# Per-tile expert lookup for the feed-forward stage: packed codes in SBUF, one code per four tiles, read on three engines

A Trainium2 kernel in raw Bass, reviewed for correctness before it was run.

## The reference

~~~python
import numpy as np
import jax
import jax.numpy as jnp
def _softmax(x, axis=-1):
    return jax.nn.softmax(x, axis=axis)
def _gelu(x):
    return jax.nn.gelu(x, approximate=True)
def _silu(x):
    return jax.nn.silu(x)
def _sigmoid(x):
    return jax.nn.sigmoid(x)
def _layernorm(x, axis=-1, eps=1e-05):
    m = jnp.mean(x, axis=axis, keepdims=True)
    v = jnp.var(x, axis=axis, keepdims=True)
    return (x - m) / jnp.sqrt(v + eps)
def _scatter_add(tgt, idx, src, axis=0):
    return tgt.at[idx].add(src)
def _segment_sum(src, seg, n):
    return jax.ops.segment_sum(src, seg, n)
kernel_name = 'mk_vit_tower_cls_d1_tok_img768_r4_be69f2'
def setup_inputs(seed: int=0):
    np.random.seed(seed)
    _w = jnp.asarray
    def _rec_inputs():
        import jax
        import jax.numpy as jnp
        _rk = jax.random.key(seed)
        x = -0.00016672 + 0.999947 * jax.random.normal(jax.random.fold_in(_rk, 1), (128, 3, 224, 224), jnp.float32)
        cls_tok = 0.02 * jax.random.normal(jax.random.fold_in(_rk, 5), (1, 1, 192), jnp.float32)
        return (x, cls_tok)
    x, cls_tok = _rec_inputs()
    def _L0_tok_setup():
        import jax, jax.numpy as jnp
        import numpy as np
        B, C, H, W = (64, 3, 96, 96)
        PS = 16
        PATCH_DIM = C * PS * PS
        EMBED_DIM = 192
        def patchify(x):
            b, c, h, w = x.shape
            n_p = h // PS
            p = x.reshape(b, c, n_p, PS, n_p, PS)
            p = p.transpose(0, 1, 2, 4, 3, 5)
            p = p.reshape(b, c, n_p * n_p, PS * PS)
            p = p.transpose(0, 2, 1, 3)
            return p.reshape(b, n_p * n_p, c * PS * PS)
        key = jax.random.key(seed)
        k1, k2, k3 = jax.random.split(key, 3)
        x = jax.random.normal(k1, (B, C, H, W), dtype=jnp.float32)
        scale = 1.0 / np.sqrt(PATCH_DIM)
        W_proj = jax.random.uniform(k2, (EMBED_DIM, PATCH_DIM), dtype=jnp.float32, minval=-scale, maxval=scale)
        b_proj = jax.random.uniform(k3, (EMBED_DIM,), dtype=jnp.float32, minval=-scale, maxval=scale)
        return {'x': x, 'W_proj': W_proj, 'b_proj': b_proj}
    _L0_tok_all = _L0_tok_setup()
    _L0_tok_in = {k: v for k, v in _L0_tok_all.items() if k in ('W_proj', 'b_proj')}
    del _L0_tok_all
    def _L0_attn_setup():
        import jax, jax.numpy as jnp
        import numpy as np
        SEQ_LEN = 1024
        EMB = 3
        FILTER_ORDER = 16
        CH = 192
        BATCH = 16
        SHIFT = 0.0
        MODULATE = True
        USE_BIAS = True
        FAST_DECAY_PCT = 0.3
        SLOW_DECAY_PCT = 1.5
        TARGET = 0.01
        def _pos_emb(L):
            t = jnp.linspace(0.0, 1.0, L)
            bands = (EMB - 1) // 2
            t_rescaled = jnp.linspace(0.0, float(L - 1), L)
            w = 2.0 * jnp.pi * t_rescaled / L
            f = jnp.linspace(0.0001, float(max(bands - 1, 0)), bands)
            z_c = jnp.exp(-1j * f[None, :] * w[:, None])
            z = jnp.concatenate([t[:, None], jnp.real(z_c), jnp.imag(z_c)], axis=-1)
            return (z.astype(jnp.float32), t.astype(jnp.float32))
        def _implicit_filter(L, w1, b1, w2, b2, w3, b3, freq, deltas_abs):
            z, t = _pos_emb(L)
            h = jnp.sin(freq * (z @ w1.T + b1))
            h = jnp.sin(freq * (h @ w2.T + b2))
            h = h @ w3.T + b3
            if MODULATE:
                decay = jnp.exp(-t[:, None] * deltas_abs[None, :])
                h = h * (decay + SHIFT)
            return h
        def fft_conv(u, k):
            seqlen = u.shape[-2]
            fft_size = 2 * seqlen
            u_f = jnp.fft.rfft(u.astype(jnp.float32), n=fft_size, axis=-2)
            k_f = jnp.fft.rfft(k.astype(jnp.float32), n=fft_size, axis=-2) / fft_size
            y = jnp.fft.irfft(u_f * k_f, n=fft_size, axis=-2)[..., :seqlen, :]
            return y.astype(u.dtype)
        key = jax.random.key(seed)
        ks = jax.random.split(key, 8)
        u = jax.random.normal(ks[0], (BATCH, SEQ_LEN, CH), dtype=jnp.float32)
        w1 = jax.random.normal(ks[1], (FILTER_ORDER, EMB), dtype=jnp.float32) * 0.5
        b1 = jax.random.normal(ks[2], (FILTER_ORDER,), dtype=jnp.float32) * 0.1
        w2 = jax.random.normal(ks[3], (FILTER_ORDER, FILTER_ORDER), dtype=jnp.float32) * 0.25
        b2 = jax.random.normal(ks[4], (FILTER_ORDER,), dtype=jnp.float32) * 0.1
        w3 = jax.random.normal(ks[5], (CH, FILTER_ORDER), dtype=jnp.float32) * 0.25
        b3 = jax.random.normal(ks[6], (CH,), dtype=jnp.float32) * 0.1
        freq = jnp.ones((FILTER_ORDER,), dtype=jnp.float32)
        max_decay = np.log(TARGET) / FAST_DECAY_PCT
        min_decay = np.log(TARGET) / SLOW_DECAY_PCT
        deltas_abs = jnp.abs(jnp.linspace(min_decay, max_decay, CH)).astype(jnp.float32)
        bias = jax.random.normal(ks[7], (CH,), dtype=jnp.float32)
        return {'u': u, 'w1': w1, 'b1': b1, 'w2': w2, 'b2': b2, 'w3': w3, 'b3': b3, 'freq': freq, 'deltas_abs': deltas_abs, 'bias': bias}
    _L0_attn_all = _L0_attn_setup()
    _L0_attn_in = {k: v for k, v in _L0_attn_all.items() if k in ('w1', 'b1', 'w2', 'b2', 'w3', 'b3', 'freq', 'deltas_abs', 'bias')}
    del _L0_attn_all
    def _L0_ffn_setup():
        import jax, jax.numpy as jnp
        import numpy as np
        B, T, E = (2, 256, 192)
        H = 768
        N_EXP = 4
        key = jax.random.key(seed)
        ks = jax.random.split(key, 8)
        s_e = 1.0 / np.sqrt(E)
        s_h = 1.0 / np.sqrt(H)
        return {'x': jax.random.normal(ks[0], (B, T, E), dtype=jnp.float32), 'Wg': jax.random.uniform(ks[1], (E, N_EXP), minval=-s_e, maxval=s_e, dtype=jnp.float32), 'bg': jax.random.uniform(ks[2], (N_EXP,), minval=-s_e, maxval=s_e, dtype=jnp.float32), 'W1': jax.random.uniform(ks[3], (N_EXP, E, H), minval=-s_e, maxval=s_e, dtype=jnp.float32), 'b1': jax.random.uniform(ks[4], (N_EXP, H), minval=-s_e, maxval=s_e, dtype=jnp.float32), 'W2': jax.random.uniform(ks[5], (N_EXP, H, E), minval=-s_h, maxval=s_h, dtype=jnp.float32), 'b2': jax.random.uniform(ks[6], (N_EXP, E), minval=-s_h, maxval=s_h, dtype=jnp.float32)}
    _L0_ffn_all = _L0_ffn_setup()
    _L0_ffn_in = {k: v for k, v in _L0_ffn_all.items() if k in ('Wg', 'bg', 'W1', 'b1', 'W2', 'b2')}
    del _L0_ffn_all
    return {'x': x, 'cls_tok': cls_tok, 'L0_tok_W_proj': _L0_tok_in['W_proj'], 'L0_tok_b_proj': _L0_tok_in['b_proj'], 'L0_attn_w1': _L0_attn_in['w1'], 'L0_attn_b1': _L0_attn_in['b1'], 'L0_attn_w2': _L0_attn_in['w2'], 'L0_attn_b2': _L0_attn_in['b2'], 'L0_attn_w3': _L0_attn_in['w3'], 'L0_attn_b3': _L0_attn_in['b3'], 'L0_attn_freq': _L0_attn_in['freq'], 'L0_attn_deltas_abs': _L0_attn_in['deltas_abs'], 'L0_attn_bias': _L0_attn_in['bias'], 'L0_ffn_Wg': _L0_ffn_in['Wg'], 'L0_ffn_bg': _L0_ffn_in['bg'], 'L0_ffn_W1': _L0_ffn_in['W1'], 'L0_ffn_b1': _L0_ffn_in['b1'], 'L0_ffn_W2': _L0_ffn_in['W2'], 'L0_ffn_b2': _L0_ffn_in['b2']}
def reference(x, cls_tok, L0_tok_W_proj, L0_tok_b_proj, L0_attn_w1, L0_attn_b1, L0_attn_w2, L0_attn_b2, L0_attn_w3, L0_attn_b3, L0_attn_freq, L0_attn_deltas_abs, L0_attn_bias, L0_ffn_Wg, L0_ffn_bg, L0_ffn_W1, L0_ffn_b1, L0_ffn_W2, L0_ffn_b2):
    import jax
    import jax.numpy as jnp
    def _L0_tok_ref(x, W_proj, b_proj):
        import jax, jax.numpy as jnp
        import numpy as np
        B, C, H, W = (64, 3, 96, 96)
        PS = 16
        PATCH_DIM = C * PS * PS
        EMBED_DIM = 192
        def patchify(x):
            b, c, h, w = x.shape
            n_p = h // PS
            p = x.reshape(b, c, n_p, PS, n_p, PS)
            p = p.transpose(0, 1, 2, 4, 3, 5)
            p = p.reshape(b, c, n_p * n_p, PS * PS)
            p = p.transpose(0, 2, 1, 3)
            return p.reshape(b, n_p * n_p, c * PS * PS)
        patches = patchify(x)
        return jnp.einsum('bnd,ed->bne', patches, W_proj) + b_proj
    def _L0_attn_ref(u, w1, b1, w2, b2, w3, b3, freq, deltas_abs, bias):
        import jax, jax.numpy as jnp
        import numpy as np
        SEQ_LEN = 1024
        EMB = 3
        FILTER_ORDER = 16
        CH = 192
        BATCH = 16
        SHIFT = 0.0
        MODULATE = True
        USE_BIAS = True
        FAST_DECAY_PCT = 0.3
        SLOW_DECAY_PCT = 1.5
        TARGET = 0.01
        def _pos_emb(L):
            t = jnp.linspace(0.0, 1.0, L)
            bands = (EMB - 1) // 2
            t_rescaled = jnp.linspace(0.0, float(L - 1), L)
            w = 2.0 * jnp.pi * t_rescaled / L
            f = jnp.linspace(0.0001, float(max(bands - 1, 0)), bands)
            z_c = jnp.exp(-1j * f[None, :] * w[:, None])
            z = jnp.concatenate([t[:, None], jnp.real(z_c), jnp.imag(z_c)], axis=-1)
            return (z.astype(jnp.float32), t.astype(jnp.float32))
        def _implicit_filter(L, w1, b1, w2, b2, w3, b3, freq, deltas_abs):
            z, t = _pos_emb(L)
            h = jnp.sin(freq * (z @ w1.T + b1))
            h = jnp.sin(freq * (h @ w2.T + b2))
            h = h @ w3.T + b3
            if MODULATE:
                decay = jnp.exp(-t[:, None] * deltas_abs[None, :])
                h = h * (decay + SHIFT)
            return h
        def fft_conv(u, k):
            seqlen = u.shape[-2]
            fft_size = 2 * seqlen
            u_f = jnp.fft.rfft(u.astype(jnp.float32), n=fft_size, axis=-2)
            k_f = jnp.fft.rfft(k.astype(jnp.float32), n=fft_size, axis=-2) / fft_size
            y = jnp.fft.irfft(u_f * k_f, n=fft_size, axis=-2)[..., :seqlen, :]
            return y.astype(u.dtype)
        L = u.shape[-2]
        k = _implicit_filter(L, w1, b1, w2, b2, w3, b3, freq, deltas_abs)
        y = fft_conv(u, k)
        if USE_BIAS:
            y = y + u * bias
        return y
    def _L0_ffn_ref(x, Wg, bg, W1, b1, W2, b2):
        import jax, jax.numpy as jnp
        import numpy as np
        B, T, E = (2, 256, 192)
        H = 768
        N_EXP = 4
        gate_logits = jnp.einsum('bte,en->btn', x, Wg) + bg
        top = jnp.argmax(gate_logits, axis=-1)
        h = jax.nn.gelu(jnp.einsum('bte,neh->nbth', x, W1) + b1[:, None, None, :], approximate=False)
        y = jnp.einsum('nbth,nhe->nbte', h, W2) + b2[:, None, None, :]
        onehot = jax.nn.one_hot(top, N_EXP, dtype=x.dtype)
        out = jnp.einsum('nbte,btn->bte', y, onehot)
        return out
    h = _L0_tok_ref(x, L0_tok_W_proj, L0_tok_b_proj)
    h = jnp.concatenate([jnp.broadcast_to(cls_tok, (h.shape[0], 1, h.shape[2])), h], axis=1)
    h = h + _L0_attn_ref(_layernorm(h, axis=-1), L0_attn_w1, L0_attn_b1, L0_attn_w2, L0_attn_b2, L0_attn_w3, L0_attn_b3, L0_attn_freq, L0_attn_deltas_abs, L0_attn_bias)
    h = h + _L0_ffn_ref(_layernorm(h, axis=-1), L0_ffn_Wg, L0_ffn_bg, L0_ffn_W1, L0_ffn_b1, L0_ffn_W2, L0_ffn_b2)
    return h
_drawn_inputs = setup_inputs
def setup_inputs(seed=0):
    import zlib
    import numpy as np
    out = dict(_drawn_inputs(seed))
    spreads = {'L0_attn_freq': (1.0, 0.6)}
    factors = {'L0_attn_w1': 18.589,
     'L0_attn_b1': 26.782,
     'L0_attn_w2': 47.408,
     'L0_attn_b2': 65.865,
     'L0_attn_w3': 16.861,
     'L0_attn_b3': 53.464,
     'L0_attn_deltas_abs': 200.0,
     'L0_ffn_b1': 4.427,
     'L0_ffn_b2': 3.041}
    for name, (base, spread) in spreads.items():
        noise = np.random.default_rng([zlib.crc32(name.encode()), seed]).standard_normal(out[name].shape)
        drawn = base * np.exp(spread * noise) if base else spread * noise
        out[name] = jnp.asarray(drawn.astype(out[name].dtype))
    for name, factor in factors.items():
        out[name] = (out[name] * factor).astype(out[name].dtype)
    return out
~~~

## The kernel before

This version passed the check below.

Parts that the change does not touch are left out, as marked.

~~~python
from contextlib import ExitStack
import math
import concourse.bass as bass
from concourse import mybir
P = 128
F32 = mybir.dt.float32
F16 = mybir.dt.float16
I32 = mybir.dt.int32
ALU = mybir.AluOpType
ACT = mybir.ActivationFunctionType
AX_X = mybir.AxisListType.X
B, IC, IMG = 128, 3, 224
PS = 16
G = IMG // PS
L = 1 + G * G
D = 192
E = 4
HID = 768
FO = 16
EPS = 1e-5
KC = IC * PS * PS // P
ROWS = 8
CHUNK = ROWS * IMG
HALF = G // 2
HT = HALF * P
CG = 4
NCG = D // CG
L1 = L - P
PADDED = P - 1 + L
SKEW_SLOTS = 4
ROW = 196
STAT0, STAT1, TOKEN = 192, 193, 194
TS = 256
NB = HID // P
WAVES = (74, 123)
TG = 4
PB = 2 * D // P
AHEAD = 6
WSCALE = 64.0
LOW = 64
NOWHERE = 1 << 20
MAGIC = 1.5 * 2.0 ** 23
WAVE_TILES = tuple((n * P + E * (TS - 1)) // TS for n in WAVES)
NT = sum(WAVE_TILES)
W1F = E * HID
W2F = E * NB * D
WF = 2 * W1F + W2F
SEND, SEND_FIRST = 4, 6
assert SEND_FIRST + SEND * WAVE_TILES[0] >= 2 * WAVE_TILES[1]
assert sum(WAVES) == L and WAVE_TILES[0] % 4 == 0 and TG % 2 == 0
def vit_block(nc, x, cls_tok, wprojT, b_proj, zT, trow, fw1T, fw2T, fw3T, fcols, f3cols,
              w_gate, b_gate, w1, b1c, w2, b2, ident_d, triu_d, tokno_d, padno_d, tileno_d, out):
    kpad = nc.dram_tensor("kpad", (D, PADDED), F32).ap()
    wsplit = nc.dram_tensor("wsplit", (P, 2 * WF), F16).ap()
    rows = nc.dram_tensor("rows", (NT * TS, ROW), F32).ap()
    out_rows = out.rearrange("b t c -> (b t) c")
    x_chunks = x.rearrange("b c (r y) w -> b c r (y w)", y=ROWS)
    with ExitStack() as whole:
        def sem(name):
            return whole.enter_context(nc.semaphore(name))
        def sb(stack, name, shape, dt=F32):
            return stack.enter_context(nc.sbuf_tensor(name, shape, dt))
        H = sb(whole, "H", [P, L, ROW])
# ... lines 64 to 70 left out
def stage_a(nc, sem, sb, H, Hflat, ident, x_chunks, cls_tok, wprojT, b_proj, zT, trow, fw1T, fw2T, fw3T,
            fcols, f3cols, w1, w2, ident_d, kpad, wsplit):
    with ExitStack() as st:
# ... lines 74 to 79 left out
        tp = [st.enter_context(nc.psum_tensor(f"tp{i}", [P, 1024], F32)) for i in range(2)]
        acc = st.enter_context(nc.psum_tensor("acc", [P, 8, 256], F32))
# ... lines 82 to 106 left out
 sem(s) for s in ("turned", "high", "low", "half_acc", "bn_done", "stats_done"))
# ... lines 108 to 229 left out
        def _(dve):
# ... lines 231 to 258 left out
            dve.wait_ge(f_dve, nd[0])
            f_step(dve.tensor_scalar(kp[:, :, P - 1:PADDED], kp[:, :, P - 1:PADDED], 1.0 / (2 * L), None, ALU.mult))
            f_step(dve.tensor_tensor(kp[:, :, P - 1], kp[:, :, P - 1], f3[:, 4:6], ALU.add))
            dve.wait_ge(wsp_hi, 2)
            dve.scalar_tensor_tensor(w_hl[:, 1, :], w_raw, WSCALE, w_hl[:, 0, :], ALU.mult,
                                     ALU.subtract).then_inc(wsp_lo, 1)
            def pairs(v):
                return v.rearrange("p t (h s) -> p t h s", h=2)[:, :, :, 1:3]
            dve.wait_ge(cls_in, 16)
            dve.bn_stats(bn[:, 0, :], H[:, 0, 0:D]).then_inc(bn_done, 1)
# ... lines 269 to 274 left out
            def tokens_out(hn, t0):
                for i0, i1, c in ((0, 4, 1), (4, HALF, 2)):
                    dve.wait_ge(half_acc, 2 * KC * (hn + 1) - 2 + c)
                    dve.scalar_tensor_tensor(
                        H[:, bass.ds(t0 + i0, i1 - i0), 0:D], acc[:, i0:i1, 0:D], 1 / WSCALE,
                        bp[:, :].rearrange("p (o e) -> p o e", o=1).to_broadcast([P, i1 - i0, D]),
                        ALU.mult, ALU.add).then_inc(half_out[c - 1], 1)
            def statistics(hn, i0, i1):
                waits(dve, (cls_in, 16), (half_out[0], hn + 1), (half_out[1], hn + 1),
                      (stats_done, (len(SHARE) - 1) * hn + SHARE.index(i0) + 1))
                for i in range(i0, i1):
                    dve.bn_stats(bn[:, i, :], H[:, bass.ds(1 + HALF * hn + i, 1), 0:D].rearrange("p o c -> p (o c)")
                                 ).then_inc(bn_done, 1)
                dve.wait_ge(bn_done, HALF * hn + i1 + 1)
                dve.tensor_copy(H[:, bass.ds(1 + HALF * hn + i0, i1 - i0), D:D + 4], pairs(bn[:, i0:i1, :])
                                ).then_inc(stats_done, 1)
            SHARE = (0, 2, 3, 5, 6, 7)
            def half_steps(half, hn, first=False, last=False):
                q0 = KC * hn
                for k in range(1, KC):
                    low_part(half * KC + k, q0 + k)
                    if not first:
                        statistics(hn - 1, SHARE[k - 1], SHARE[k])
                if not last:
                    low_part(half * KC + KC, q0 + KC)
                tokens_out(hn, 1 + HALF * hn)
            low_part(0, 0)
            half_steps(0, 0, first=True)
            half_steps(1, 1)
            for g0, g1 in ((1, 3), (3, G - 1)):
# ... lines 305 to 315 left out
        @block.gpsimd
        def _(pool):
            def order(n, gy, q):
                waits(pool, (consts_in, 16 * 10), (chunk_in[n % KC], 16 * (gy + 1)), (turned, q - 1))
                dst, src = patches(n, 1)
                pool.tensor_copy(dst, src).then_inc(ordered[1], 1)
            order(0, 0, 0)
            order(1, 0, 1)
            pool.wait_ge(f_dve, 20)
            pool.dma_start(kpad.rearrange("(h p) l -> p h l", h=2), kp).then_inc(kpad_out, 16)
            for n in range(2, 2 * KC):
                order(n, 0, n)
            with pool.Fori(1, G) as gy:
                for n in range(2 * KC):
                    order(n, gy, 2 * KC * gy + n)
            pool.wait_ge(kpad_out, 16)
def stage_b(nc, sem, sb, H, ident, kpad):
    with ExitStack() as st:
# ... lines 334 to 342 left out
        tp0 = st.enter_context(nc.psum_tensor("tp0b", [P, 2, 512], F32))
        tp1 = st.enter_context(nc.psum_tensor("tp1b", [L1, 2, 512], F32))
        yps = st.enter_context(nc.psum_tensor("yps", [P, 2, CG, 256], F32))
# ... lines 346 to 350 left out
        def skew_dma(sp, g, s):
            src = kpad[bass.ds(CG * g, CG), 0:L]
            src = bass.AP(src.tensor, src.offset, [[1, P], [PADDED, CG], [1, L]])
            sp.dma_start(skew[:, s, :, :], src).then_inc(skew_in[s], 16)
        @block.sync
        def _(sp):
            for s in range(SKEW_SLOTS):
                skew_dma(sp, s, s)
            with sp.Fori(1, NCG // SKEW_SLOTS) as it:
                for s in range(SKEW_SLOTS):
                    g = it * SKEW_SLOTS + s
                    sp.wait_ge(conv, g - SKEW_SLOTS + 1)
                    skew_dma(sp, g, s)
        @block.vector
        def _(dve):
# ... lines 366 to 371 left out
            step(dve.tensor_tensor(m1[:, :], m_even, m_odd, ALU.add))
            step(dve.tensor_scalar(m1[:, :], m1[:, :], 0.5, None, ALU.mult))
            step(dve.tensor_tensor(t1[:, :], m_even, m_odd, ALU.subtract))
            step(dve.scalar_tensor_tensor(t1[:, :], t1[:, :], 0.25 * D, t1[:, :], ALU.mult, ALU.mult))
# ... lines 376 to 390 left out
            def add(g, s):
                dve.wait_ge(conv, g + 1)
                h = Hc[:, bass.ds(CG * g, CG), :]
                dve.tensor_tensor(h, yps[:, s, :, 0:L], h, ALU.add).then_inc(added, 1)
            scale(0, 0)
            scale(1, 1)
            with dve.Fori(0, NCG // 2 - 1) as it:
                for s in range(2):
                    scale(2 * it + s + 2, s)
                    add(2 * it + s, s)
            for s in range(2):
                add(NCG - 2 + s, s)
            dve.wait_ge(added, NCG)
        @block.gpsimd
        def _(pool):
            pool.wait_ge(ln1, 2)
            def centre(g, s):
                wait(pool, normed, g - 1)
                pool.tensor_tensor(dif[:, s, :, :], Hc[:, bass.ds(CG * g, CG), :],
                                   m1[:, :].rearrange("p (o t) -> p o t", o=1).to_broadcast([P, CG, L]),
                                   ALU.subtract).then_inc(centred, 1)
            centre(0, 0)
            centre(1, 1)
            with pool.Fori(1, NCG // 2) as it:
                for s in range(2):
                    centre(2 * it + s, s)
        @block.scalar
        def _(act):
# ... lines 419 to 426 left out
            evacuate(1, 1)
            with act.Fori(1, NCG // 2) as it:
                for s in range(2):
                    evacuate(2 * it + s, s)
        @block.tensor
        def _(pe):
            def turn(g, s):
# ... lines 434 to 438 left out
                mm.then_inc(turned, 1)
            def convolve(g, s, slot, uses):
                pe.wait_ge(evac0, 2 * g + 2)
                pe.wait_ge(skew_in[slot], 16 * uses)
                wait(pe, added, g - 1)
                for c in range(CG):
# ... lines 445 to 453 left out
            for s in range(SKEW_SLOTS):
                convolve(s, s % 2, s, 1)
                turn(s + 2, s % 2)
            with pe.Fori(1, NCG // SKEW_SLOTS - 1) as it:
                for s in range(SKEW_SLOTS):
                    g = it * SKEW_SLOTS + s
                    convolve(g, s % 2, s, it + 1)
                    turn(g + 2, s % 2)
            for s in range(SKEW_SLOTS):
# ... lines 463 to 466 left out
GROUPS = tuple((n + TG - 1) // TG for n in WAVES)
def gate_groups(eng, w, group):
    g0, g1 = sum(GROUPS[:w]), sum(GROUPS[:w + 1])
    def tokens(g):
        return 0 if g >= g1 else TG if g < g1 - 1 else WAVES[w] - TG * (GROUPS[w] - 1)
    pairs = (g1 - g0 - 4) // 2
    for g in range(g0, g0 + 2):
        group(g, g % 2, tokens(g), tokens(g + 1))
    with eng.Fori(1, pairs + 1) as it:
        for j in range(2):
            group(2 * it + g0 + j, (g0 + j) % 2, TG, TG)
    for g in range(g0 + 2 + 2 * pairs, g1):
        group(g, g % 2, tokens(g), tokens(g + 1))
def tile_loop(eng, tile):
    for i in range(4):
        tile(i, i, 0, first=i == 0)
    with eng.Fori(1, NT // 4 - 1) as it:
        for r in range(4):
            tile(4 * it + r, r, it)
    for i in range(4 * (NT // 4 - 1), NT):
        tile(i, i % 4, i // 4, last=i == NT - 1)
def waits(eng, constant, *counts):
    counts = [(sem, value if isinstance(value, int) else eng.to_reg(value)) for sem, value in counts]
    eng.wait_ge(*constant)
    for sem, value in counts:
        wait(eng, sem, value)
def wait(eng, sem, value):
    if isinstance(value, int) and value <= 0:
        return
    eng.wait_ge(sem, value)
def stage_c(nc, sem, sb, H, Hflat, ident, w_gate, b_gate, b1c, b2, triu_d, tokno_d, padno_d, tileno_d,
            wsplit, rows, out_rows):
    with ExitStack() as st:
        w1s = sb(st, "w1s", [P, 2, 2 * W1F], F16)
        b1s = sb(st, "b1s", [P, E * NB])
        b2s = sb(st, "b2s", [P, E, D])
        dest = [sb(st, f"dest{w}", [P, n], I32) for w, n in enumerate(WAVES)]
        paddest = [sb(st, f"paddest{w}", [P, 8], I32) for w in range(2)]
        padrow = sb(st, "padrow", [P, ROW])
        experts = sb(st, "experts", [1, NT], I32)
        gate_stack = ExitStack()
        gs = gate_stack
        NW = max(P, *WAVES)
        wg_raw = sb(gs, "wg_raw", [P, PB, 2 * E])
        wg = sb(gs, "wg", [P, PB, 2, 2 * E], F16)
        bg = sb(gs, "bg", [P, E])
        triu = sb(gs, "triu", [P, P])
        ones = sb(gs, "ones", [P, NW])
        padno = sb(gs, "padno", [P, 8])
        padpos = sb(gs, "padpos", [P, 8])
        padt = sb(gs, "padt", [P, 8])
        tileno = sb(gs, "tileno", [1, NT])
        tilee = sb(gs, "tilee", [1, NT])
        tilet = sb(gs, "tilet", [1, NT])
        tokno = sb(gs, "tokno", [P, L], I32)
        bn = sb(gs, "bn2", [P, L, 6])
        v2 = sb(gs, "v2", [P, NW])
        t2 = sb(gs, "t2", [P, NW])
        xn4 = sb(gs, "xn4", [P, 2, TG, D])
        hTh = sb(gs, "hTh", [P, 2, TG // 2 * PB * P], F16)
        hTl = sb(gs, "hTl", [P, 2, TG // 2 * PB * P], F16)
        lg = (xn4[:, :, :, :].rearrange("p s i c -> p (s i c)")[:, 0:(NW + NW % 2) * E]
              .rearrange("p (t e) -> p t e", e=E))
        oh = sb(gs, "oh", [P, E, NW])
        pos = sb(gs, "pos", [P, E, NW])
        mx = sb(gs, "mx", [P, NW])
        cnt = sb(gs, "cnt", [P, 8 * E])
        gate_stack.close()
        w2s = sb(st, "w2s", [P, 2, W2F], F16)
        at = [0]
        def take(shape, dt=F32, parts=P):
            n = math.prod(shape) * (1 if dt != F16 else 2) // (1 if dt != F16 else 4)
            v = Hflat[0:parts, at[0]:at[0] + n]
            at[0] += n
# ... lines 541 to 543 left out
            names = "abcd"[:len(shape)]
            return v.rearrange(f"p ({' '.join(names)}) -> p {' '.join(names)}", **dict(zip(names[1:], shape[1:])))
        xt = take([4, 2, ROW])
        xn = take([2, 2, D])
        xT = take([2, 2 * TS], F16)
        xTl = take([2, TS], F16)
        gel = take([NB, TS])
        gh = take([2, NB, TS], F16)
        gl = take([2, NB, TS], F16)
        z = take([2, 2, ROW])
        zi = [take([2]).bitcast(I32) for s in range(2)]
        ps = st.enter_context(nc.psum_tensor("cps", [P, 8, 512], F32))
        cc, w1_in, w2_in, sorted0, sorted1 = (sem(s) for s in ("c_consts", "w1_in", "w2_in", "sorted0", "sorted1"))
        g_bn, g_sqrt, g_norm, g_turn, g_high, g_low, g_logit, g_step, wg_high, wg_low = (
            sem(s) for s in ("g_bn", "g_sqrt", "g_norm", "g_turn", "g_high", "g_low", "g_logit",
                             "g_step", "wg_high", "wg_low"))
        ready = [sem(f"dest_ready{w}") for w in range(2)]
        oh_ready, cnt_ready, stats_ready = sem("oh_ready"), sem("cnt_ready"), sem("stats_ready")
        x_in = [sem(f"x_in{s}") for s in range(4)]
        scattered = [sem(f"scattered{s}") for s in range(2)]
        (xn_ready, xT_turned, xT_high, xT_low, g1_done, gel_done, gh_done, gs_done, y_done, z_done, o_done,
         zi_done) = (
            sem(s) for s in ("xn_ready", "xT_turned", "xT_high", "xT_low", "g1_done", "gel_done", "gh_done",
                             "gs_done", "y_done", "z_done", "o_done", "zi_done"))
        block = st.enter_context(nc.Block())
        def turned_tokens(s):
            return ps[:, 2 * s:2 * s + 2, :].rearrange("p a b -> p (a b)")[:, 0:TG // 2 * PB * P]
        def expert_of(eng, i):
            return eng.value_load(experts[0:1, bass.ds(i, 1)], min_val=0, max_val=E - 1)
        def x_rows(i):
            return rows[bass.ds(TS * i, TS), :].rearrange("(p j) c -> p (j c)", j=2)
        def send(pool, w, n0, n1):
            for n in range(n0, n1):
                t = n - WAVES[w]
                source, place = ((H[:, sum(WAVES[:w]) + n, :], dest[w][:, n:n + 1]) if t < 0 else
                                 (padrow[:, :], paddest[w][:, t:t + 1]))
                pool.indirect_dma_start(out=rows, out_offset=bass.IndirectOffsetOnAxis(ap=place, axis=0),
                                        in_=source, in_offset=None, bounds_check=NT * TS - 1,
                                        oob_is_err=False).then_inc((sorted0, sorted1)[w], 16)
        @block.sync
        def _(sp):
            for dst, src in ((wg_raw[:, :, :], w_gate),
                             (bg[:, :], b_gate.partition_broadcast(P)), (triu[:, :], triu_d),
                             (padno[:, :], padno_d), (tileno[:, :], tileno_d), (tokno[:, :], tokno_d),
                             (b1s[:, :], b1c),
                             (b2s[:, :, :].rearrange("p e c -> p (e c)"),
                              b2.rearrange("e c -> (e c)").partition_broadcast(P))):
                sp.dma_start(dst, src).then_inc(cc, 16)
            for h in range(2):
                sp.dma_start(w1s[:, h, :], wsplit[:, h * WF:h * WF + 2 * W1F]).then_inc(w1_in, 16)
            sp.wait_ge(ready[1], 1)
            for h in range(2):
                sp.dma_start(w2s[:, h, :], wsplit[:, h * WF + 2 * W1F:(h + 1) * WF]).then_inc(w2_in, 16)
# ... lines 597 to 602 left out
            for i in range(4):
                load(i, i)
            with sp.Fori(1, n0 // 4) as it:
                for s in range(4):
                    load(4 * it + s, s)
            sp.wait_ge(sorted1, 16 * 2 * WAVE_TILES[1])
            with sp.Fori(n0 // 4, NT // 4) as it:
                for s in range(4):
                    load(4 * it + s, s)
            for i in range(NT // 4 * 4, NT):
                load(i, i % 4)
        @block.vector
        def _(dve):
            n = [0]
            def step(ins):
                ins.then_inc(g_step, 1)
                n[0] += 1
                dve.wait_ge(g_step, n[0])
            dve.wait_ge(cc, 16 * 8)
            step(dve.memset(padrow[:, :], 0.0))
            step(dve.tensor_scalar(padrow[:, TOKEN:TOKEN + 1].bitcast(I32), padrow[:, 0:1], float(NOWHERE), None, ALU.add))
            step(dve.memset(ones[:, :], 1.0))
            step(dve.tensor_copy(H[:, :, TOKEN].bitcast(I32), tokno[:, :]))
            dve.wait_ge(wg_high, 1)
            dve.scalar_tensor_tensor(wg[:, :, 1, :], wg_raw[:, :, :], WSCALE, wg[:, :, 0, :], ALU.mult,
                                     ALU.subtract).then_inc(wg_low, 1)
            def stats(t):
                dve.bn_stats(bn[:, bass.ds(t, 1), :].rearrange("p o s -> p (o s)"),
                             H[:, bass.ds(t, 1), 0:D].rearrange("p o c -> p (o c)")).then_inc(g_bn, 1)
            with dve.Fori(0, WAVES[0] // 9) as it:
                for i in range(9):
                    stats(9 * it + i)
            for t in range(WAVES[0] // 9 * 9, WAVES[0]):
                stats(t)
            t0, tile0 = 0, 0
            for w, nw in enumerate(WAVES):
                nt = WAVE_TILES[w]
                dve.wait_ge(g_bn, t0 + nw)
                mean, var = H[:, t0:t0 + nw, STAT0], H[:, t0:t0 + nw, STAT1]
                v, t_, r = v2[:, 0:nw], t2[:, 0:nw], mx[:, 0:nw]
                m_even, s_even, m_odd, s_odd = (bn[:, t0:t0 + nw, c] for c in (1, 2, 4, 5))
# ... lines 644 to 647 left out
                step(dve.tensor_tensor(mean, m_even, m_odd, ALU.add))
                step(dve.tensor_scalar(mean, mean, 0.5, None, ALU.mult))
                dve.tensor_scalar(v, v, 1.0 / D, EPS, ALU.mult, ALU.add).then_inc(stats_ready, 1)
                dve.wait_ge(g_sqrt, w + 1)
# ... lines 652 to 656 left out
                step(dve.tensor_tensor(t_, mean, r, ALU.mult))
                step(dve.tensor_scalar(var, t_, -1.0, None, ALU.mult))
                dve.tensor_copy(mean, r).then_inc(stats_ready, 1)
                def group(g, s, k, ahead, w=w):
# ... lines 661 to 693 left out
                step(dve.tensor_copy(tot, pos[:, :, nw - 1]))
                step(dve.tensor_scalar(size, tot, 1.0 / TS, (TS - 1.0) / TS - 0.5 + 0.5 / TS, ALU.mult, ALU.add))
                step(dve.tensor_scalar(size, size, MAGIC, None, ALU.add))
                step(dve.tensor_scalar(size, size, MAGIC, float(TS), ALU.subtract, ALU.mult))
                step(dve.tensor_tensor_scan(end, ones[:, 0:E], size, 0.0, ALU.mult, ALU.add))
                step(dve.tensor_tensor(base, end, size, ALU.subtract))
                step(dve.tensor_tensor(gap, size, tot, ALU.subtract))
                step(dve.tensor_tensor_scan(pad_at, ones[:, 0:E], gap, 0.0, ALU.mult, ALU.add))
                pw = pos[:, :, 0:nw]
                step(dve.tensor_tensor(pw, pw, column[:, :, 0:nw], ALU.subtract))
                step(dve.tensor_tensor(pw, before[:, :, 0:nw], pw, ALU.add))
                step(dve.tensor_tensor(pw, pw, base.rearrange("p (e o) -> p e o", o=1).to_broadcast([P, E, nw]), ALU.add))
                step(dve.tensor_tensor(pw, pw, oh[:, :, 0:nw], ALU.mult))
                step(dve.tensor_reduce(v, pw.rearrange("p e t -> p t e"), AX_X, ALU.add))
                step(dve.tensor_scalar(dest[w][:, :], v, float(TS * tile0), None, ALU.add))
                step(dve.tensor_scalar(padpos[:, :], padno[:, :], tot[:, 0:1], None, ALU.add))
                for e in range(1, E):
                    step(dve.tensor_scalar(padt[:, :], padno[:, :], pad_at[:, e - 1:e], tot[:, e:e + 1], ALU.is_ge, ALU.mult))
                    step(dve.tensor_tensor(padpos[:, :], padpos[:, :], padt[:, :], ALU.add))
                step(dve.tensor_scalar(paddest[w][:, :], padpos[:, :], float(TS * tile0), None, ALU.add))
                te, tt, tn = (a[:, tile0:tile0 + nt] for a in (tilee, tilet, tileno))
                step(dve.tensor_scalar(te, tn, base[0:1, 1:2], None, ALU.is_ge))
                for e in range(2, E):
                    step(dve.tensor_scalar(tt, tn, base[0:1, e:e + 1], None, ALU.is_ge))
                    step(dve.tensor_tensor(te, te, tt, ALU.add))
                dve.tensor_copy(experts[:, tile0:tile0 + nt], te).then_inc(ready[w], 1)
                dve.wait_ge(ready[w], 1)
                t0 += nw
                tile0 += nt
            def split_x(i, s):
                dve.wait_ge(xT_high, i + 1)
                dve.tensor_tensor(xTl[:, s, :], ps[:, 7, 0:TS], xT[:, s, 0:TS], ALU.subtract).then_inc(xT_low, 1)
                dve.tensor_tensor(xT[0:LOW, s, TS:2 * TS], ps[LOW:P, 7, TS:2 * TS], xT[LOW:P, s, TS:2 * TS],
                                  ALU.subtract).then_inc(xT_low, 1)
            def split_h(i, s, b):
                dve.wait_ge(gel_done, NB * i + b + 2)
                wait(dve, y_done, i - 1)
                dve.tensor_copy(gh[:, s, b:b + 2, :], gel[:, b:b + 2, :]).then_inc(gh_done, 1)
                dve.wait_ge(gh_done, NB // 2 * i + b // 2 + 1)
                dve.tensor_tensor(gl[:, s, b:b + 2, :], gel[:, b:b + 2, :], gh[:, s, b:b + 2, :],
                                  ALU.subtract).then_inc(gs_done, 1)
            def output(i, s):
                dve.wait_ge(y_done, i + 1)
                dve.wait_ge(z_done, i + 1)
                dve.scalar_tensor_tensor(z[:, s, :, 0:D], ps[:, 5 + s, :].rearrange("p (j c) -> p j c", j=2)[:, :, 0:D],
                                         1 / WSCALE, z[:, s, :, 0:D], ALU.mult, ALU.add).then_inc(o_done, 1)
            def tile(i, r, it, first=False, last=False):
                split_h(i, r % 2, 0)
                split_h(i, r % 2, 2)
                if not last:
                    split_x(i + 1, (r + 1) % 2)
                split_h(i, r % 2, 4)
                if not first:
                    output(i - 1, (r + 1) % 2)
            split_x(0, 0)
            tile_loop(dve, tile)
            output(NT - 1, (NT - 1) % 2)
        @block.scalar
        def _(act):
            act.wait_ge(cc, 16 * 8)
            act.activation(wg[:, :, 0, :], wg_raw[:, :, :], ACT.Copy, scale=WSCALE).then_inc(wg_high, 1)
            for w, nw in enumerate(WAVES):
# ... lines 756 to 758 left out
                def normalise(g, s, k=TG, w=w):
                    wait(act, g_turn, g - 1)
                    tb = TG * (g - sum(GROUPS[:w])) + sum(WAVES[:w])
                    for i in range(k):
                        t = tb + i
                        row = H[:, bass.ds(t, 1), :].rearrange("p o c -> p (o c)")
                        act.activation(xn4[:, s, i, :], row[:, 0:D], ACT.Identity, bias=row[:, STAT1:STAT1 + 1],
                                       scale=row[:, STAT0:STAT0 + 1]).then_inc(g_norm, 1)
# ... lines 767 to 774 left out
                gate_groups(act, w, group)
            def norm_x(i, x_slot, s, uses):
                act.wait_ge(x_in[x_slot], 16 * uses)
                wait(act, xT_turned, i - 1)
                for j in range(2):
                    row = xt[:, x_slot, j, :]
                    a = act.activation(xn[:, s, j, :], row[:, 0:D], ACT.Identity, bias=row[:, STAT1:STAT1 + 1],
                                       scale=row[:, STAT0:STAT0 + 1])
                a.then_inc(xn_ready, 1)
            def high_x(i, s):
                act.wait_ge(xT_turned, i + 1)
                wait(act, g1_done, NB * (i - 1))
                act.activation(xT[:, s, :], ps[:, 7, :], ACT.Copy).then_inc(xT_high, 1)
            def gelu(i, b, r, ex):
                bank = (2 * r + b) % 4
                act.wait_ge(g1_done, NB * i + b + 1)
                wait(act, gs_done, NB // 2 * (i - 1) + b // 2 + 1)
                act.activation(gel[:, b, :], ps[:, bank, 0:TS], ACT.Gelu,
                               bias=b1s[:, bass.ds(NB * ex + b, 1)], scale=1 / WSCALE).then_inc(gel_done, 1)
            def tile(i, r, it, first=False, last=False):
                ex = expert_of(act, i)
                for b in range(NB):
                    gelu(i, b, r, ex)
                    if b == 2 and not last:
                        high_x(i + 1, (r + 1) % 2)
                    if b == 4 and not (isinstance(i, int) and i + 2 >= NT):
                        norm_x(i + 2, (r + 2) % 4, r % 2, it + (r + 2) // 4 + 1)
            act.wait_ge(ready[1], 1)
            norm_x(0, 0, 0, 1)
            norm_x(1, 1, 1, 1)
            high_x(0, 0)
            tile_loop(act, tile)
        @block.tensor
        def _(pe):
            pe.wait_ge(cc, 16 * 8)
            pe.wait_ge(wg_low, 1)
            for w, nw in enumerate(WAVES):
                def turn(g, s, k=TG, w=w):
                    pe.wait_ge(g_norm, TG * (g - sum(GROUPS[:w])) + sum(WAVES[:w]) + k)
# ... lines 814 to 819 left out
                def logits(g, s, k=TG, w=w):
# ... lines 821 to 823 left out
                    for i in range((k + 1) // 2 * PB):
                        blk, n, c = slice(i * P, (i + 1) * P), i % PB, 2 * E * tb + 4 * E * (i // PB)
                        pe.matmul(psl[:, bass.ds(c, 4 * E)], hTh[:, s, blk], wg[:, n, :, :].rearrange("p h e -> p (h e)"),
                                  start=(n == 0), stop=False, skip_group_check=True)
                        mm = pe.matmul(psl[:, bass.ds(c, 2 * E)], hTl[:, s, blk], wg[:, n, 0, :],
                                       start=False, stop=(n == PB - 1), skip_group_check=True)
                    mm.then_inc(g_logit, 1)
                g0 = sum(GROUPS[:w])
                if w:
                    pe.wait_ge(ready[w - 1], 1)
                def group(g, s, k, ahead):
                    if ahead:
# ... lines 836 to 845 left out
                mm.then_inc(cnt_ready, 1)
            pe.wait_ge(ready[1], 1)
            pe.wait_ge(w1_in, 32)
            def turn_x(i, s):
# ... lines 850 to 852 left out
                for j in range(2):
                    pe.transpose(ps[:, 7, j * P:(j + 1) * P], xn[:, s, j, 0:P], ident[:, :])
                    mm = pe.transpose(ps[:, 7, TS + j * P:TS + (j + 1) * P], xn[:, s, j, LOW:D], ident[:, :])
                mm.then_inc(xT_turned, 1)
            def layer1(i, b, r, s, ex):
                bank = (2 * r + b) % 4
                if b == 0:
                    pe.wait_ge(xT_low, 2 * i + 2)
                wait(pe, gel_done, NB * i + b - 3)
                o = ps[:, bank, 0:TS]
                for n, (h, part, mov) in enumerate(((0, 0, xT[:, s, 0:TS]), (1, 0, xT[:, s, 0:TS]), (0, 0, xTl[:, s, :]),
                                                    (0, 1, xT[:, s, TS:2 * TS]), (1, 1, xT[:, s, TS:2 * TS]))):
                    mm = pe.matmul(o, w1s[:, h, bass.ds(ex * HID + part * W1F + b * P, P)], mov,
                                   start=(n == 0), stop=(n == 4))
                mm.then_inc(g1_done, 1)
            def layer2(i, b, s, ex):
                if b == 0:
                    wait(pe, o_done, i - 1)
                if b % 2 == 0:
                    pe.wait_ge(gs_done, NB // 2 * i + b // 2 + 1)
                for j in range(2):
                    t = slice(j * P, (j + 1) * P)
                    o = ps[:, 5 + s, j * TS:j * TS + D]
                    for n, (g, h) in enumerate(((gh, 0), (gh, 1), (gl, 0))):
                        mm = pe.matmul(o, g[:, s, b, t], w2s[:, h, bass.ds(ex * (NB * D) + b * D, D)],
                                       start=(b == 0 and j == 0 and n == 0), stop=(b == NB - 1 and n == 2),
                                       skip_group_check=True)
                if b == NB - 1:
                    mm.then_inc(y_done, 1)
            def tile(i, r, it, first=False, last=False):
                ex = expert_of(pe, i)
                prev = None if first else expert_of(pe, i - 1)
                for b in range(NB):
                    layer1(i, b, r, r % 2, ex)
                    if not first:
                        layer2(i - 1, b, (r + 1) % 2, prev)
                    if b == 2 and not last:
                        turn_x(i + 1, (r + 1) % 2)
            turn_x(0, 0)
            pe.wait_ge(w2_in, 32)
            tile_loop(pe, tile)
            prev = expert_of(pe, NT - 1)
            for b in range(NB):
                layer2(NT - 1, b, (NT - 1) % 2, prev)
        @block.gpsimd
        def _(pool):
            pool.wait_ge(ready[0], 1)
            send(pool, 0, 0, 2 * WAVE_TILES[0])
            def residual(i, x_slot, s, uses):
                ex = expert_of(pool, i)
                waits(pool, (ready[1], 1), (x_in[x_slot], 16 * uses), (scattered[s], uses_scatter(i, s)))
                bias = b2s[:, bass.ds(ex, 1), :].to_broadcast([P, 2, D])
                pool.tensor_copy(zi[s], xt[:, x_slot, :, TOKEN].bitcast(I32)).then_inc(zi_done, 1)
                pool.tensor_tensor(z[:, s, :, 0:D], xt[:, x_slot, :, 0:D], bias, ALU.add).then_inc(z_done, 1)
            def uses_scatter(i, s):
                return 32 * (i // 2) if isinstance(i, int) else 16 * (i - s)
            def store(i, s):
                waits(pool, (ready[1], 1), (o_done, i + 1), (zi_done, i + 1))
                for j in range(2):
                    pool.indirect_dma_start(out=out_rows, out_offset=bass.IndirectOffsetOnAxis(ap=zi[s][:, j:j + 1], axis=0),
                                            in_=z[:, s, j, 0:D], in_offset=None, bounds_check=B * L - 1,
                                            oob_is_err=False).then_inc(scattered[s], 16)
            def tile(i, r, it, first=False, last=False):
                residual(i, r, r % 2, it + 1)
                if not first:
                    store(i - 1, (r + 1) % 2)
            for i in range(WAVE_TILES[0]):
                tile(i, i % 4, i // 4, first=i == 0)
                send(pool, 1, *(min(SEND_FIRST + SEND * j, 2 * WAVE_TILES[1]) if j else 0 for j in (i, i + 1)))
            with pool.Fori(WAVE_TILES[0] // 4, NT // 4) as it:
                for r in range(4):
                    tile(4 * it + r, r, it)
            for i in range(NT // 4 * 4, NT):
                tile(i, i % 4, i // 4)
            store(NT - 1, (NT - 1) % 2)
            for s in range(2):
                pool.wait_ge(scattered[s], 32 * ((NT - s + 1) // 2))
def kernel(x, cls_tok, L0_tok_W_proj, L0_tok_b_proj, L0_attn_w1, L0_attn_b1, L0_attn_w2, L0_attn_b2, L0_attn_w3,
           L0_attn_b3, L0_attn_freq, L0_attn_deltas_abs, L0_attn_bias, L0_ffn_Wg, L0_ffn_bg, L0_ffn_W1, L0_ffn_b1,
# ... lines 932 to 935 left out
    def a(v):
        return np.ascontiguousarray(v)
    t = np.linspace(0.0, 1.0, L, dtype=np.float32)
    w = (np.float32(2 * np.pi) * np.linspace(0.0, float(L - 1), L, dtype=np.float32) / np.float32(L)).astype(np.float32)
    fw = np.float32(0.0001) * w
    z = np.stack([t, np.cos(fw), -np.sin(fw)]).astype(np.float32)
# ... lines 942 to 945 left out
    arrays = {
# ... lines 947 to 956 left out
        "triu_d": np.triu(np.ones((P, P), np.float32), 1),
        "tokno_d": a((p[:, None] * L + np.arange(L)[None]).astype(np.int32)),
        "padno_d": a((np.arange(8)[None] * P + p[:, None]).astype(np.float32)),
        "tileno_d": np.concatenate([np.arange(n) * TS for n in WAVE_TILES]).astype(np.float32)[None],
    }
    nc = bacc.Bacc("TRN2", target_bir_lowering=False, num_devices=1)
    args = {n: nc.dram_tensor(n, v.shape, mybir.dt.from_np(v.dtype), kind="ExternalInput").ap() for n, v in arrays.items()}
    out = nc.dram_tensor("out", (B, L, D), F32, kind="ExternalOutput").ap()
    vit_block(nc, **args, out=out)
    return run_bass_kernel_spmd(nc, [arrays], core_ids=[0]).results[0]["out"]
~~~

## The change

Scalar, Tensor and Pool each need the expert number of every 256-token tile, and each used to load it from SBUF for every tile. The change packs five base-4 digits into one int32 code: the tile before a group of four, then the four tiles themselves. Each engine then loads the code of a group of four tiles into a register and takes the expert out with a shift and a mask. Vector builds the codes once, after the second gating wave, and now signals each wave through the write of `paddest`.

~~~diff
--- before.py
+++ after.py
@@ -502,9 +502,9 @@
         b2s = sb(st, "b2s", [P, E, D])
         dest = [sb(st, f"dest{w}", [P, n], I32) for w, n in enumerate(WAVES)]
         paddest = [sb(st, f"paddest{w}", [P, 8], I32) for w in range(2)]
         padrow = sb(st, "padrow", [P, ROW])
-        experts = sb(st, "experts", [1, NT], I32)
+        codes = sb(st, "codes", [1, NT // 4 + 1], I32)
         gate_stack = ExitStack()
         gs = gate_stack
         NW = max(P, *WAVES)
         wg_raw = sb(gs, "wg_raw", [P, PB, 2 * E])
@@ -515,9 +515,9 @@
         padno = sb(gs, "padno", [P, 8])
         padpos = sb(gs, "padpos", [P, 8])
         padt = sb(gs, "padt", [P, 8])
         tileno = sb(gs, "tileno", [1, NT])
-        tilee = sb(gs, "tilee", [1, NT])
+        tilee = sb(gs, "tilee", [1, 4 * (NT // 4 + 2)])
         tilet = sb(gs, "tilet", [1, NT])
         tokno = sb(gs, "tokno", [P, L], I32)
         bn = sb(gs, "bn2", [P, L, 6])
         v2 = sb(gs, "v2", [P, NW])
@@ -567,10 +567,15 @@
                              "gs_done", "y_done", "z_done", "o_done", "zi_done"))
         block = st.enter_context(nc.Block())
         def turned_tokens(s):
             return ps[:, 2 * s:2 * s + 2, :].rearrange("p a b -> p (a b)")[:, 0:TG // 2 * PB * P]
-        def expert_of(eng, i):
-            return eng.value_load(experts[0:1, bass.ds(i, 1)], min_val=0, max_val=E - 1)
+        def expert_reader(eng):
+            code = [None]
+            def expert(r, k):
+                if r == 0:
+                    code[0] = eng.value_load(codes[0:1, bass.ds(k, 1)], min_val=0, max_val=E ** 5 - 1)
+                return (code[0] >> (2 * r + 2)) & (E - 1)
+            return expert
         def x_rows(i):
             return rows[bass.ds(TS * i, TS), :].rearrange("(p j) c -> p (j c)", j=2)
         def send(pool, w, n0, n1):
             for n in range(n0, n1):
@@ -621,8 +626,9 @@
             dve.wait_ge(cc, 16 * 8)
             step(dve.memset(padrow[:, :], 0.0))
             step(dve.tensor_scalar(padrow[:, TOKEN:TOKEN + 1].bitcast(I32), padrow[:, 0:1], float(NOWHERE), None, ALU.add))
             step(dve.memset(ones[:, :], 1.0))
+            step(dve.memset(tilee[:, :], 0.0))
             step(dve.tensor_copy(H[:, :, TOKEN].bitcast(I32), tokno[:, :]))
             dve.wait_ge(wg_high, 1)
             dve.scalar_tensor_tensor(wg[:, :, 1, :], wg_raw[:, :, :], WSCALE, wg[:, :, 0, :], ALU.mult,
                                      ALU.subtract).then_inc(wg_low, 1)
@@ -709,15 +715,22 @@
                 step(dve.tensor_scalar(padpos[:, :], padno[:, :], tot[:, 0:1], None, ALU.add))
                 for e in range(1, E):
                     step(dve.tensor_scalar(padt[:, :], padno[:, :], pad_at[:, e - 1:e], tot[:, e:e + 1], ALU.is_ge, ALU.mult))
                     step(dve.tensor_tensor(padpos[:, :], padpos[:, :], padt[:, :], ALU.add))
-                step(dve.tensor_scalar(paddest[w][:, :], padpos[:, :], float(TS * tile0), None, ALU.add))
-                te, tt, tn = (a[:, tile0:tile0 + nt] for a in (tilee, tilet, tileno))
+                te, tt, tn = tilee[:, 1 + tile0:1 + tile0 + nt], tilet[:, tile0:tile0 + nt], tileno[:, tile0:tile0 + nt]
                 step(dve.tensor_scalar(te, tn, base[0:1, 1:2], None, ALU.is_ge))
                 for e in range(2, E):
                     step(dve.tensor_scalar(tt, tn, base[0:1, e:e + 1], None, ALU.is_ge))
                     step(dve.tensor_tensor(te, te, tt, ALU.add))
-                dve.tensor_copy(experts[:, tile0:tile0 + nt], te).then_inc(ready[w], 1)
+                if w == 1:
+                    code = tilet[:, 0:NT // 4 + 1]
+                    by4 = tilee[:, :].rearrange("p (k r) -> p k r", r=4)
+                    step(dve.tensor_copy(code, by4[:, 0:NT // 4 + 1, 0]))
+                    for r in range(1, 5):
+                        step(dve.scalar_tensor_tensor(code, by4[:, r // 4:r // 4 + NT // 4 + 1, r % 4], float(E ** r), code,
+                                                      ALU.mult, ALU.add))
+                    step(dve.tensor_copy(codes[:, :], code))
+                dve.tensor_scalar(paddest[w][:, :], padpos[:, :], float(TS * tile0), None, ALU.add).then_inc(ready[w], 1)
                 dve.wait_ge(ready[w], 1)
                 t0 += nw
                 tile0 += nt
             def split_x(i, s):
@@ -790,10 +803,11 @@
                 act.wait_ge(g1_done, NB * i + b + 1)
                 wait(act, gs_done, NB // 2 * (i - 1) + b // 2 + 1)
                 act.activation(gel[:, b, :], ps[:, bank, 0:TS], ACT.Gelu,
                                bias=b1s[:, bass.ds(NB * ex + b, 1)], scale=1 / WSCALE).then_inc(gel_done, 1)
+            expert = expert_reader(act)
             def tile(i, r, it, first=False, last=False):
-                ex = expert_of(act, i)
+                ex = expert(r, it)
                 for b in range(NB):
                     gelu(i, b, r, ex)
                     if b == 2 and not last:
                         high_x(i + 1, (r + 1) % 2)
@@ -878,11 +892,12 @@
                                        start=(b == 0 and j == 0 and n == 0), stop=(b == NB - 1 and n == 2),
                                        skip_group_check=True)
                 if b == NB - 1:
                     mm.then_inc(y_done, 1)
+            expert = expert_reader(pe)
             def tile(i, r, it, first=False, last=False):
-                ex = expert_of(pe, i)
-                prev = None if first else expert_of(pe, i - 1)
+                ex = expert(r, it)
+                prev = None if first else expert(r - 1, it)
                 for b in range(NB):
                     layer1(i, b, r, r % 2, ex)
                     if not first:
                         layer2(i - 1, b, (r + 1) % 2, prev)
@@ -890,17 +905,18 @@
                         turn_x(i + 1, (r + 1) % 2)
             turn_x(0, 0)
             pe.wait_ge(w2_in, 32)
             tile_loop(pe, tile)
-            prev = expert_of(pe, NT - 1)
+            prev = expert((NT - 1) % 4, NT // 4)
             for b in range(NB):
                 layer2(NT - 1, b, (NT - 1) % 2, prev)
         @block.gpsimd
         def _(pool):
             pool.wait_ge(ready[0], 1)
             send(pool, 0, 0, 2 * WAVE_TILES[0])
+            expert = expert_reader(pool)
             def residual(i, x_slot, s, uses):
-                ex = expert_of(pool, i)
+                ex = expert(x_slot, uses - 1)
                 waits(pool, (ready[1], 1), (x_in[x_slot], 16 * uses), (scattered[s], uses_scatter(i, s)))
                 bias = b2s[:, bass.ds(ex, 1), :].to_broadcast([P, 2, D])
                 pool.tensor_copy(zi[s], xt[:, x_slot, :, TOKEN].bitcast(I32)).then_inc(zi_done, 1)
                 pool.tensor_tensor(z[:, s, :, 0:D], xt[:, x_slot, :, 0:D], bias, ALU.add).then_inc(z_done, 1)
~~~

## The check

The check is the build for the chip, then a run in the instruction-level simulator with its race detector on. The run must end, and the outputs must be finite and agree with the reference within bounds. The ways it can end:

A. it passes
B. a data race: two accesses to the same memory (SBUF, PSUM or DRAM) that nothing orders, a PSUM bank conflict among them
C. a semaphore race: a wait that different increments can meet, or an increment or clear that is not ordered with a wait and can change what the wait sees
D. deadlock or hang: instructions wait on each other for ever, whether the build finds the cycle, the simulator stops, or the run times out
E. NaN or inf turns up in an output or on the way
F. wrong values: finite, but they differ from the reference by more than the check allows
G. a read of memory that was never written or still holds another tile's data, or an access out of bounds
H. the build refuses the kernel: no space, an operand or instruction that the hardware rules do not allow, or a check of the builder such as low-precision accumulation
I. the chip stops the program with an error

## The review, before the run

**Expert codes on Pool (highest risk).** `codes` is written only under `if w == 1:`, by `step(dve.tensor_copy(codes[:, :], code))`. What publishes it is therefore `ready[1]`. The old `experts` array was written once per wave, so `ready[0]` already covered tiles 0 to 39.

Pool starts with `pool.wait_ge(ready[0], 1)` and issues 80 indirect DMAs with no further wait. It then enters `residual(0, 0, 0, 1)`. The first line there is `ex = expert(x_slot, uses - 1)`, which at `r == 0` emits `eng.value_load(codes[0:1, bass.ds(k, 1)], ...)` with k = 0. The line `waits(pool, (ready[1], 1), ...)` comes after it.

So nothing orders Pool's load of `codes[0]` with Vector's write of `codes`. The old code had the same order of lines, but `experts[0]` was already complete at `ready[0]`.

The timing is bad as well. While Pool issues its 80 DMAs, Vector still has 31 gate groups and a long chain of small steps before it writes the codes. Pool probably loads first and gets whatever an earlier stage left there. That register then serves tiles 0 to 3, which would add the wrong `b2s` row. Loads for k ≥ 1 come after `ready[1]` and are ordered.

The race detector should report this pair. If the simulator objects to the stale or unwritten bytes at the load itself, it stops there first.

**Codes on Scalar and Tensor.** Both run `wait_ge(ready[1], 1)` before `tile_loop`, so their loads are ordered.

**Packing arithmetic.** NT = 40 + 65 = 105 and NT // 4 = 26, so `codes` has 27 entries. `tilee` has 112 elements, which is 28 rows of four. Tile i sits at `tilee[1 + i]`. Digit 0 of code k is tile 4k−1, and digit r+1 is tile 4k+r.
- The shift `2 * r + 2` matches this, and r = −1 gives shift 0.
- The fifth digit reads rows 1 to 27, which is in bounds.
- The largest code is 1023, exact in fp32 and within `max_val`.
- The tail is tile 104: k = 26, r = 0. The last `expert((NT - 1) % 4, NT // 4)` reloads the same code.

**Unwritten padding of `tilee`.** `step(dve.memset(tilee[:, :], 0.0))` covers index 0 and indices 106 to 111. Safe.

**Scratch reuse.** `code` is `tilet[:, 0:27]` and wave 1's `tt` is `tilet[:, 40:105]`. They are disjoint, and every step waits on `g_step`. Safe.

**`ready` counts.** Each wave still increments `ready[w]` once, now from the `paddest` write. `dest` and `codes` finish earlier through `step`. `padpos` is read before `ready[1]` lets the `w2s` load reuse the gate area. Safe.

**Register lifetime.** Inside each `Fori` body, r = 0 comes first and loads the code for r = 1 to 3. In Tensor, `ex` loads the new code before `prev` uses digit 0 of it. Pool passes `uses - 1`, which equals the group number. Safe.

**Space.** `codes` shrinks from 420 to 108 bytes and `tilee` grows from 420 to 448. Safe.

**Builder.** Shift and mask on a loaded register must give a bound of 0 to 3 for the dynamic slices. That is plausible but not shown, and it leaves a small chance of a refusal.

**Least trust:** the Pool `value_load` placed before the `ready[1]` wait. A `pool.wait_ge(ready[1], 1)` before the first `residual`, or the load moved below `waits`, would close it.

Chances: A 4%, B 61%, C 2%, D 2%, E 2%, F 5%, G 15%, H 5%, I 4%.
Forecast: B.

## The result

The version read memory that it had not written, or went out of bounds.

~~~text
RuntimeError: Attempt to read data for sbuf tensor codes (id: 32) accessed memory that's potentially conflicting with
  - skew (line 62, 
~~~

## The repair

A later version passed the same check. Against the failing version:

~~~diff
--- before.py
+++ after.py
@@ -907,18 +907,19 @@
             pe.wait_ge(w2_in, 32)
             tile_loop(pe, tile)
             prev = expert((NT - 1) % 4, NT // 4)
             for b in range(NB):
                 layer2(NT - 1, b, (NT - 1) % 2, prev)
         @block.gpsimd
         def _(pool):
             pool.wait_ge(ready[0], 1)
             send(pool, 0, 0, 2 * WAVE_TILES[0])
+            pool.wait_ge(ready[1], 1)
             expert = expert_reader(pool)
             def residual(i, x_slot, s, uses):
                 ex = expert(x_slot, uses - 1)
                 waits(pool, (ready[1], 1), (x_in[x_slot], 16 * uses), (scattered[s], uses_scatter(i, s)))
                 bias = b2s[:, bass.ds(ex, 1), :].to_broadcast([P, 2, D])
                 pool.tensor_copy(zi[s], xt[:, x_slot, :, TOKEN].bitcast(I32)).then_inc(zi_done, 1)
                 pool.tensor_tensor(z[:, s, :, 0:D], xt[:, x_slot, :, 0:D], bias, ALU.add).then_inc(z_done, 1)
             def uses_scatter(i, s):
                 return 32 * (i // 2) if isinstance(i, int) else 16 * (i - s)
~~~

## Why

**The fault.** Pool loads `codes[0]` before anything has written `codes`.

`codes` has one writer, `step(dve.tensor_copy(codes[:, :], code))`, which stands under `if w == 1:`. The signal that publishes it to the other engines is `ready[1]`, raised by the later write of `paddest[1]`. The array it replaced was written once per wave, by `dve.tensor_copy(experts[:, tile0:tile0 + nt], te).then_inc(ready[w], 1)`. Under that scheme `ready[0]` already covered tiles 0 to 39.

**Order of events on Pool.** Pool runs `pool.wait_ge(ready[0], 1)` and then `send(pool, 0, 0, 2 * WAVE_TILES[0])`. With `WAVE_TILES[0]` = (74 · 128 + 4 · 255) // 256 = 40, that is 80 indirect DMAs with no wait between them.

The first tile then calls `residual(0, 0, 0, 1)`. Its first line is `ex = expert(x_slot, uses - 1)`, here `expert(0, 0)`. Since r is 0, this emits `eng.value_load(codes[0:1, bass.ds(k, 1)], ...)` with k = 0. The wait on `ready[1]` sits one line lower, in `waits(pool, (ready[1], 1), ...)`, so it cannot hold the load back.

**What Vector is doing meanwhile.** After it raises `ready[0]`, it still has the combining of wave 1's statistics, its 31 gate groups (123 tokens in fours) and the chain of placement steps. The write of `codes` comes only after these.

**The message.** It reports a read of the "sbuf tensor codes" that met memory "potentially conflicting with" `skew`. `skew` is stage B's buffer, filled by `skew_dma`. Stage C places `codes` over some of the same bytes, and those bytes had not been written as `codes` when the load ran. The simulator therefore refused the read itself, before any report of a race. Line 62 is the `return` of the helper `sb`, which makes every SBUF tensor in the code shown, so that number does not single out a place.

**The repair.** One line is added, `pool.wait_ge(ready[1], 1)`, after wave 0's sends and before the first `residual`. It removes the fault. `codes` is written through `step`, so Vector has waited for that write before it issues the `paddest[1]` write that increments `ready[1]`. Any Pool load after the new wait therefore sees finished codes.

This is a cure and not a silencing, because the missing order now exists. The 80 sends of wave 0 stay in front of the wait and can still overlap wave 1's gating. The `(ready[1], 1)` entries in `residual` and `store` become redundant as ordering on Pool. Nothing else in the repair changes.

**The other readers.** Scalar and Tensor both run `wait_ge(ready[1], 1)` before `tile_loop`. The repair leaves them and the packing arithmetic untouched, and the repaired version passed.

**What is not settled.** The message is cut off and names neither the engine nor the instruction. Pool follows from the code and from the repair, which touches Pool alone. What the race detector would have said about the same pair is not known, because the run stopped at the read. Moving the load below `waits` in `residual` should also cure it; not run.

## On a chip

Yes, going by the code: nothing orders the load with the write, and the Trainium skill's page "Trainium Architecture — The Big Picture" says engines run in parallel and synchronise only through semaphores. If Pool loads early, the register holds leftover bytes, and `(code[0] >> (2 * r + 2)) & (E - 1)` turns them into some number from 0 to 3. Tiles 0 to 3 could then add the wrong row of `b2s` without any error; this was not run on a chip.

## The review in hindsight

The review named the cause, the line and the cure, but forecast B with 61% and gave G only 15%. The step that decided the cause was setting `ready[0]` against the `if w == 1:` over the only write of `codes`.

The letter went wrong at "The race detector should report this pair." Just before it, the review had concluded that "Pool probably loads first and gets whatever an earlier stage left there". If that holds, the load itself reads bytes never written as `codes`, and a check of the read fires at that moment. The later write that would complete a racing pair has not happened yet.

The review even wrote that the simulator "stops there first" if it objects to the stale or unwritten bytes, yet kept this as a side branch. The code made it the main one. `codes` belongs to stage C's own stack, its single write comes after 31 more gate groups, and stage B's `skew` had lived in SBUF before it.

## What to carry to other kernels

When a value that was published in steps is now published once at the end, list every reader and find the wait on the new signal that stands before its first read in that engine's own order. A wait one line below the read does not count, and a read that an earlier signal used to cover may now be uncovered.

When the unordered reader most likely runs before the first write of a buffer placed over an earlier stage's memory, expect the simulator to refuse the read before a race is reported.
